# A change to a kernel

A Trainium2 kernel in raw Bass. Each change is traced through the code before it is run; then its result is given, and at the end why.

## The inputs

From the reference program:

~~~python
kernel_name = 'mk_decoder_preln_d1_seqx_r8_92bb44'
~~~

The reference program's inputs, by name, type and shape:

~~~text
x: float32 [8, 256, 256]
ctx_1024: float32 [8, 64, 128]
mask_BxS2_bf1: bool [8, 64]
L0_attn_weight_qkv: float32 [3072, 256]
L0_attn_weight_proj: float32 [256, 2048]
L0_xattn_Wq: float32 [256, 2048]
L0_xattn_Wk: float32 [128, 1024]
L0_xattn_Wv: float32 [128, 1024]
L0_xattn_Wo: float32 [2048, 256]
L0_ffn_gate_kernel: float32 [256, 8]
L0_ffn_w0_kernel: float32 [8, 256, 512]
L0_ffn_w1_kernel: float32 [8, 256, 512]
L0_ffn_wo_kernel: float32 [8, 512, 256]
~~~

## The kernel

This version passes the check below. Parts that the changes do not touch are left out, as marked.

~~~python
import math
from contextlib import ExitStack
import concourse.bass as bass
from concourse import mybir
F32 = mybir.dt.float32
F32R = mybir.dt.float32r
BF16 = mybir.dt.bfloat16
I32 = mybir.dt.int32
U8 = mybir.dt.uint8
ALU = mybir.AluOpType
ACT = mybir.ActivationFunctionType
AX_X = mybir.AxisListType.X
P = 128
EPS = 1e-5
NEG = -1e30
# ... lines 16 to 24 left out
def keep_busy(pe, out, square, times):
    for _ in range(times):
        pe.matmul(out, square, square, start=True, stop=True, skip_group_check=True)
# ... lines 28 to 33 left out
class Banks:
# ... lines 35 to 42 left out
    def count(self, name):
        return self.at[name][1]
def self_attention(nc, cm, w_qkv, w_proj):
    S, HID, NT, D, HC = cm.S, cm.HID, cm.NT, P, cm.HC
    NH = w_proj.shape[1]
    NKV = (w_qkv.shape[2] // D - NH) // 2
    QPG = NH // NKV
    PAIRS, TP, TT = cm.PAIRS, cm.TP, cm.TT
    SCALE = float(D) ** -0.5
    UNITS = 2 * NH
    GROUPS = UNITS // QPG
    ALL = PAIRS * UNITS
    CW = P + 2 * P
    AFTER = 9
    LAG = 3
    x_all, ident, bank = cm.x_all, cm.ident, cm.bank
    hole, wide, high_end = cm.Room(cm, "a", cm.Z_AT, cm.KEEP_AT), cm.Room(cm, "a", cm.W_AT + 16384, cm.WO_AT), \
        cm.Room(cm, "a", cm.WO_AT + 4096, cm.END)
    def sem(name):
        return cm.sems.enter_context(nc.semaphore("a_" + name))
    nobody = hole.tile("nobody", [P, cm.ROW])
    causal = hole.tile("causal", [P, CW])
    prob = hole.tile("prob", [P, 3, CW])
    negmax = hole.tile("negmax", [P, 4, 2])
    rowsum = hole.tile("rowsum", [P, 4, 2])
    rinv = hole.tile("rinv", [P, 4, 2])
# ... lines 69 to 108 left out
    masked_ready, exp_done = sem("masked_ready"), sem("exp_done")
    rinv_ready, prob_ready = sem("rinv_ready"), sem("prob_ready")
    y_full, x_updated = [sem("y_full0"), sem("y_full1")], [sem("x_updated0"), sem("x_updated1")]
    first = [(("xt", 0, 0), "q"), (("xt", 0, 1), "t"), (("k", 0, 0), "o0"), (("q", 0, 0, 0), "o1"),
             (("q", 0, 0, 1), "y0"), (("q", 0, 0, 2), "q")]
# ... lines 114 to 186 left out
    def attention_sync(sp):
        sp.dma_start(x_all[:, 0:TT, :], x_v[:, 0:TT, :]).then_inc(x_loaded, 16)
        for n in PIECES:
            sp.dma_start(staged[n], view[n]).then_inc(w_loaded[n], 16)
        sp.dma_start(x_all[:, TT:, :], x_v[:, TT:, :]).then_inc(x_rest_loaded, 16)
# ... lines 192 to 197 left out
        sp.dma_start(cm.out[NT * P:, :], nobody[:, 0:HID]).then_inc(cm.cleared, 16)
        last = ("xt", PAIRS - 1, 1)
        sp.wait_ge(full[banks.bank(last)], banks.count(last))
        cm.load_cross_keys(sp)
    def attention_gpsimd(pool):
        pool.memset(ident[:], 0.0).then_inc(ident_made, 1)
# ... lines 204 to 209 left out
        for at in (0, 2 * P):
            pool.affine_select(out=causal[:, at:at + P], in_=causal[:, at:at + P], compare_op=ALU.is_ge,
                               fill=NEG, base=0, pattern=[[-1, P]], channel_multiplier=1)\
# ... lines 213 to 222 left out
        for s in range(2, ALL + 2):
            u = s - 2
            pool.wait_ge(rinv_ready, u + 1)
            for i, (a, b) in enumerate(((0, P), (P, CW))):
                pool.tensor_tensor(prob[:, u % 3, a:b], prob[:, u % 3, a:b],
                                   rinv[:, u % 4, i:i + 1].to_broadcast([P, b - a]), ALU.mult)\
                    .then_inc(prob_ready, 1)
            if s % UNITS == 14 and s // UNITS + 1 < PAIRS:
                power(s // UNITS + 1)
    def attention_scalar(act, tail):
        def high(name):
            n = banks.bank(name)
            dst, width = dst_of(name)
            src = bank[n][:, 0:width]
            if name[0] == "q":
                src = by_block(name)[:, :, 1, :]
            elif len(dst.hi.shape) == 3:
                src = src.rearrange("p (a b) -> p a b", a=dst.hi.shape[1])
            act.wait_ge(full[n], banks.count(name))
            act.activation(dst.hi, src, ACT.Copy).then_inc(half[n], 1)
            if name[0] in ("q", "k"):
                act.activation(first_block(name), by_block(name)[:, :, 0, :], ACT.Copy).then_inc(half[n], 1)
        def split_hi(n):
            act.wait_ge(w_loaded[n], 16)
            act.activation(part[n].hi, staged[n], ACT.Copy).then_inc(w_hi, 1)
        def exponential(u):
            act.wait_ge(masked_ready, 2 * (u + 1))
            if u >= 3:
                act.wait_ge(full["t"], banks.count(("t", u - 3)))
            for i, (a, b) in enumerate(((0, P), (P, CW))):
                act.activation(prob[:, u % 3, a:b], masked[:, u % 2, a:b], ACT.Exp, scale=-1.0,
                               bias=negmax[:, u % 4, i:i + 1],
                               accum_out=rowsum[:, u % 4, i:i + 1]).then_inc(exp_done, 1)
# ... lines 256 to 279 left out
    def attention_vector(dve, tail):
        def low(name):
            n = banks.bank(name)
            dst, width = dst_of(name)
            src = bank[n][:, 0:width]
            if name[0] == "q":
                src = by_block(name)[:, :, 1, :]
            elif len(dst.lo.shape) == 3:
                src = src.rearrange("p (a b) -> p a b", a=dst.lo.shape[1])
            dve.wait_ge(half[n], halves(n, name))
            dve.tensor_tensor(dst.lo, src, dst.hi.bitcast(F32), ALU.subtract).then_inc(free[n], 1)
# ... lines 291 to 294 left out
        def stats(p, t):
            dve.bn_stats(ln_stats[:, t, :], x_all[:, p * TT + t, :]).then_inc(stats_done, 1)
# ... lines 297 to 302 left out
        def normalize(p, t):
            dve.wait_ge(rstd_ready, p + 1)
            dve.tensor_scalar(xn[:, t, :], x_all[:, p * TT + t, :], ln_mv[:, t, 0:1], ln_rstd[:, t:t + 1],
                              ALU.subtract, ALU.mult).then_inc(xn_ready, 1)
        def invert(u):
            dve.wait_ge(exp_done, 2 * (u + 1))
            dve.reciprocal(rinv[:, u % 4, :], rowsum[:, u % 4, :]).then_inc(rinv_ready, 1)
        def residual(p, b):
            dve.wait_ge(y_full[b], p + 1)
            xt = x_all[:, p * TT + 2 * b:p * TT + 2 * b + 2, :]
            dve.tensor_tensor(xt, bank[("y0", "y1")[b]][:].rearrange("p (t k) -> p t k", t=2), xt, ALU.add)\
                .then_inc(x_updated[b], 1)
# ... lines 315 to 329 left out
        for s in range(STEPS):
# ... lines 331 to 335 left out
            if s < ALL:
                n = banks.bank(("s", s))
                dve.wait_ge(full[n], banks.count(("s", s)))
# ... lines 339 to 366 left out
    def attention_tensor(pe, tail):
        def wait_free(name):
            n, count = banks.at[name]
# ... lines 370 to 374 left out
            else:
                pe.wait_ge(free[n], count - 1)
        def copied(name):
            n, count = banks.at[name]
            pe.wait_ge(free[n], count)
        def fill(name):
            what, p = name[0], name[1]
            n = banks.bank(name)
            wait_free(name)
            if what == "xt":
                for t in range(TT):
                    ins = pe.transpose(bank[n][:, t * P:(t + 1) * P], xn[:, t, name[2] * P:(name[2] + 1) * P],
                                       ident[:])
            elif what == "v":
                t = name[2]
                for c in range(HC):
                    ins = mm3(pe, bank[n][:], xnT[:, c, t * P:(t + 1) * P], WqkvT[:, c, V_AT:Q_AT],
                              c == 0, c == HC - 1)
            else:
                col = K_AT + name[2] * D if what == "k" else Q_AT + (QPG * name[2] + name[3]) * D
                for c in range(HC):
                    ins = mm3(pe, bank[n][:], WqkvT[:, c, col:col + D], xnT[:, c, :], c == 0, c == HC - 1)
            ins.then_inc(full[n], 1)
        def scores(u):
            p, g, b, i = unit(u)
            n = banks.bank(("s", u))
            wait_free(("s", u))
            if b == 0:
                copied(("q", p, g, i))
                if i == 0:
                    copied(("k", p, g))
            pe.matmul(bank[n][:, 0:P], q_first[:, i, b, :], k_first[:, g, b, :], start=True, stop=True,
                      skip_group_check=True)
            mm3(pe, bank[n][:, P:CW], qT[:, i, b, :], kT[:, g, b * S:b * S + S], True, True).then_inc(full[n], 1)
        def transposes(u):
            pe.wait_ge(prob_ready, 2 * (u + 1))
            wait_free(("t", u))
            for j in range(3):
                ins = pe.transpose(bank["t"][:, j * P:(j + 1) * P], prob[:, u % 3, j * P:(j + 1) * P], ident[:])
            ins.then_inc(full["t"], 1)
# ... lines 415 to 488 left out
    def projected(eng):
        last = max((s for s in range(ALL) if fill_at(s)))
        eng.wait_ge(full[banks.bank(fill_at(last))], banks.count(fill_at(last)))
    def transposed(eng):
        eng.wait_ge(full["t"], banks.count(("t", ALL - 1)))
    def summed(eng):
        eng.wait_ge(full["o1"], banks.count(("o", GROUPS * PAIRS - 1, 1)))
# ... lines 496 to 501 left out
        self.at, self.last, self.counts = {}, {}, {}
# ... lines 503 to 506 left out
        self.last[bank] = name
# ... lines 508 to 525 left out
def cross_and_experts(nc, cm, mask, Wq, Wk, Wv, Wo, gate, w0, w1, we):
    HID, NT, HC, PAIRS, TP, TT, S = cm.HID, cm.NT, cm.HC, cm.PAIRS, cm.TP, cm.TT, cm.S
    D = P
    S2 = mask.shape[1]
    NH = Wq.shape[1]
    NG = Wk.shape[1] // D
    KP = 2 * S2
    SCALE = float(D) ** -0.5
# ... lines 534 to 536 left out
    x_all, ident, bank, slots, out = cm.x_all, cm.ident, cm.bank, cm.slots, cm.out
# ... lines 538 to 540 left out
    ROW = cm.ROW
# ... lines 542 to 549 left out
    GROUPS = [(p * TT, TT) for p in range(PAIRS - 1)] + [(NT - TT, TT // 2), (NT - TT // 2, TT // 2)]
    GL = len(GROUPS) - 1
    group_of = {first + i: g for g, (first, n) in enumerate(GROUPS) for i in range(n)}
    def sem(name):
        return cm.sems.enter_context(nc.semaphore("b_" + name))
# ... lines 555 to 563 left out
    early = room(wo_room.at, wo_room.at + NG * KP * 4)
# ... lines 565 to 572 left out
    prob = room(cm.PROB_AT, cm.END).tile("prob", [P, 2, NH * S2])
    small = room(cm.SMALL_AT, cm.W_AT)
    bias_at = small.at
    bias = small.tile("bias", [P, PAIRS * KP], F32R)
# ... lines 577 to 579 left out
    rinv = small.tile("rinv", [P, 2, NH])
# ... lines 581 to 588 left out
    g_rstd = small.tile("g_rstd", [P, TT])
    g_shift = small.tile("g_shift", [P, TT])
    gate_w = small.tile("gate", [P, HC, E])
# ... lines 592 to 614 left out
    packed = [(zone_z, None), (zone_x, None), (zone_z, zone_y),
              (zone_x[:, 0:2, :], zone_x[:, 2:4, :]), (zone_n[:, 0:2, :], zone_n[:, 2:4, :])]
    rowsT_at = [cm.X_AT, cm.X_AT + pair_bytes, cm.XN_AT, cm.XN_AT, cm.PROB_AT + 64]
    rowsT = [room(at, cm.END).tile("rowsT%d" % g, [P, HC, n * P])
             for g, (at, (_, n)) in enumerate(zip(rowsT_at, GROUPS))]
# ... lines 620 to 622 left out
    before = late.tile("before", [P, E, E])
# ... lines 624 to 638 left out
    W_all = room(cm.W_AT, cm.WO_AT).tile("W", [P, 2 * E, 2, HC * MLP], F32R)
    W = Split(W_all[:, :, 0, :], W_all[:, :, 1, :])
    We = room(cm.WO_AT, cm.PT_HI_AT).tile("We", [P, E, MC, HID])
    rows = room(cm.Z_AT, cm.SMALL_AT).tile("rows", [P, ROWBUFS, ROW])
    loop = room(cm.PT_HI_AT, cm.XN_AT)
    xT = loop.split("xT", [P, 2, HC, P])
    y = loop.tile("y", [P, 2, HID])
# ... lines 646 to 651 left out
    free = {n: sem("free_" + n) for n in bank if n != "y0"}
    wo_loaded, wv_loaded, gate_loaded = sem("wo_loaded"), sem("wv_loaded"), sem("gate_loaded")
    consts = sem("consts")
    mask_ready, share_ready = sem("mask_ready"), sem("share_ready")
    ctx_masked = sem("ctx_masked")
# ... lines 657 to 662 stand in the diff
    g_shift_ready, rows_packed, rows_again = sem("g_shift_ready"), sem("rows_packed"), sem("rows_again")
    x_stored, ids_ready = sem("x_stored"), sem("ids_ready")
    routed, taken_ready, gap_ready, gap_exp = sem("routed"), sem("taken_ready"), sem("gap_ready"), sem("gap_exp")
    first_weight, second_weight, pos_ready = sem("first_weight"), sem("second_weight"), sem("pos_ready")
    sofar_ready = sem("sofar_ready")
    scattered = [sem("scattered%d" % g) for g in range(len(GROUPS))]
# ... lines 669 to 677 left out
    H0_BANKS, H1_BANKS, XT_BANK, IT_BANK, Y_BANK = ("q", "t"), ("s0", "s1"), "o0", "o1", "y0"
# ... lines 679 to 682 left out
    start = [("v", 0, 0), ("v", 0, 1)] + [("vw", 0, g) for g in range(3)] + \
            [("xt", 0, c) for c in range(HC)] + [("vw", 0, g) for g in range(3, NG)]
    def fills_at(p, t, part):
        fills = []
        if p + 1 < PAIRS:
            fills = [(name[0], p + 1) + name[1:] for name in {
                (0, 0): [], (0, 1): [], (1, 0): [("k", 0), ("v", 0)], (1, 1): [("k", 1), ("v", 1)],
                (2, 0): [("vw", g) for g in range(2)], (2, 1): [("vw", g) for g in range(2, NG // 2)],
                (3, 0): [("xt", c) for c in range(HC)] + [("m", i) for i in range(3)],
# ... lines 692 to 694 left out
        if 1 <= p < PAIRS and (t, part) == (2, 0):
            fills = [("rt", p - 1, c) for c in range(HC)] + fills
        if 1 <= p < PAIRS and (t, part) == ((3, 0) if p + 1 < PAIRS else (2, 1)):
            fills = [("gate", p - 1, 0)] + fills
# ... lines 699 to 708 left out
    def fills_first(p, t):
        return p + 1 < PAIRS or (p, t) == (PAIRS - 1, 0)
    def early_fills(p, t):
        return [name for part in range(2) for name in fills_at(p, t, part) if name[0] not in ("rt", "rank")]
    def late_fills(p, t):
        return [name for part in range(2) for name in fills_at(p, t, part) if name[0] in ("rt", "rank")]
    def packs_at(p, t):
        return p - 1 if 1 <= p < PAIRS and t == 1 else GL - 1 if (p, t) == (PAIRS - 1, 3) else None
# ... lines 717 to 720 left out
    def places_at(p, t):
        if 2 <= p < PAIRS and t == 0:
            return p - 2
        return GL - 2 if (p, t) == (PAIRS - 1, 3) else None
    def second_at(p, t):
        return p - 2 if 2 <= p < PAIRS and t == 2 else None
    def again_by(g):
        return sum(n for (_, n), (_, b) in zip(GROUPS[:g + 1], packed) if b is not None)
    def earlier_tile(p, t, by):
        q = p * TT + t - by
        return divmod(q, TT) if 0 <= q < PAIRS * TT else None
    SLOTS = [(p, t) for p in range(PAIRS) for t in range(TT)] + [(PAIRS, 0), (PAIRS, 1)]
# ... lines 733 to 782 left out
    def count(q, j, c=0):
        return j + c if q is None else q * UNROLL + (j + c)
    def wait(eng, sem, q, j, c):
        if q is not None or j + c > 0:
            eng.wait_ge(sem, count(q, j, c))
# ... lines 788 to 800 left out
    with nc.Block() as block:
        @block.sync
        def _(sp):
# ... lines 804 to 808 left out
            sp.dma_start(gate_w[:], gate.rearrange("(c p) e -> p c e", p=P)).then_inc(gate_loaded, 16)
# ... lines 810 to 829 left out
            sp.wait_ge(shifted, 2 * NT)
# ... lines 831 to 834 left out
            sp.wait_ge(x_stored, 16 * GL)
# ... lines 836 to 850 left out
        def _(pool):
# ... lines 852 to 859 left out
            def group_power(g):
                n = GROUPS[g][1]
                if g > 0:
                    pool.wait_ge(rows_packed, sum(m for _, m in GROUPS[:g]))
                pool.wait_ge(g_var_ready, g + 1)
                pool.tensor_tensor(g_rstd[:, 0:n], g_var[:, 0:n], minus_half[:, 0:n], ALU.pow).then_inc(g_rstd_ready, 1)
            def store_x(g):
# ... lines 867 to 870 left out
                pool.dma_start(out[first * P:(first + n) * P, :].rearrange("(t p) k -> p t k", p=P),
                              x_all[:, first:first + n, :]).then_inc(x_stored, 16)
            def ids(g):
# ... lines 874 to 876 left out
                if g == 1:
                    pool.wait_ge(full[order.bank(("gate", 0, 0))], order.full(("gate", 0, 0)))
                if g == 2:
                    pool.wait_ge(scattered[0], 16 * 2 * TT)
                    pool.wait_ge(full[order.bank(("gate", 1, 0))], order.full(("gate", 1, 0)))
                if g == GL - 1:
                    pool.wait_ge(scattered[1], 16 * 2 * TT)
                if g == GL:
                    for last in (("t", PAIRS - 1, TT - 2, 1), ("gate", GL - 1, 0)):
                        pool.wait_ge(full[order.bank(last)], order.full(last))
# ... lines 887 to 891 left out
            def scatter(g, k, of=None):
                first, n = GROUPS[g]
                if k == 0:
                    pool.wait_ge(pos_ready, g + 1)
                    pool.wait_ge(ids_ready, ids_by[g])
                    pool.wait_ge(first_weight, g + 1)
                    pool.wait_ge(rows_packed, first + n)
                else:
                    pool.wait_ge(second_weight, g + 1)
                    if packed[g][1] is not None:
                        pool.wait_ge(rows_again, again_by(g))
                rows_of = packed[g][k] if packed[g][k] is not None else packed[g][0]
                for t in of or range(n):
                    pool.indirect_dma_start(slots[:, :], bass.IndirectOffsetOnAxis(pos_i[:, g, k, t:t + 1], 0),
                                            rows_of[:, t, :], None).then_inc(scattered[g], 16)
# ... lines 907 to 911 left out
            pool.affine_select(earlier[:], ones[:], pattern=[[1, P]], base=-1, channel_multiplier=-1,
                               compare_op=ALU.is_ge, fill=0.0).then_inc(consts, 1)
            ids(0)
            for p, t in SLOTS:
# ... lines 916 to 926 left out
                              allow_small_or_imprecise_dtypes=True).then_inc(late_consts, 1)
                    pool.iota(steps_of[:], pattern=[[0, E], [P, NT]], base=0, channel_multiplier=0,
                              allow_small_or_imprecise_dtypes=True).then_inc(late_consts, 1)
                    pool.wait_ge(late_consts, 3)
                    pool.memset(steps_of[:, :, 0:1], -1.0).then_inc(late_consts, 1)
# ... lines 932 to 947 stand in the diff
            scatter(GL - 2, 1, range(0, 3))
            ids(GL)
            group_power(GL)
            scatter(GL - 2, 1, range(3, TT))
            for g in (GL - 1, GL):
                for k in range(2):
                    scatter(g, k)
            store_x(GL)
            pool.wait_ge(x_stored, 16 * len(GROUPS))
# ... lines 957 to 963 left out
        def _(act):
            def high(name):
                n, who = order.bank(name), order.who(name)
                if who == "dve":
                    return
                dst, src = dst_of(name)
                if name[0] == "rt" and name[1] < 2 and name[2] == 0:
                    act.wait_ge(x_stored, 16 * (name[1] + 1))
                if name[0] == "gate" and name[1] > 0:
                    act.wait_ge(taken_ready, name[1])
                if name == ("v", 0, 0):
                    act.wait_ge(mask_ready, 2)
                    act.wait_ge(share_ready, 1)
                act.wait_ge(full[n], order.full(name))
                act.activation(dst.hi if who == "both" else dst, src, ACT.Copy)\
                    .then_inc(half[n] if who == "both" else free[n], 1)
            def pack(g):
                first, n = GROUPS[g]
                if g == 0:
                    act.wait_ge(cm.cleared, 32)
                if g == 2:
                    act.wait_ge(scattered[0], 16 * 2 * TT)
# ... lines 986 to 996 stand in the diff
                    act.wait_ge(rows_packed, first + i + 1)
                    act.activation(packed[g][1][:, i, 0:HID], packed[g][0][:, i, 0:HID], ACT.Copy).then_inc(rows_again, 1)
            def exp_gap(g):
                n = GROUPS[g][1]
                act.wait_ge(gap_ready, g + 1)
                act.activation(gap[:, 0:n], gap[:, 0:n], ACT.Exp).then_inc(gap_exp, 1)
            def split_hi(*of):
                for i in of:
                    act.wait_ge(w_loaded[i // 2], 32)
                    act.activation(W.hi[:, i, :], W.lo[:, i, :].bitcast(F32), ACT.Copy).then_inc(w_hi, 1)
            def tile_highs(p, t):
                if earlier_tile(p, t, 1):
                    for j in range(2):
                        high(("t",) + tuple(earlier_tile(p, t, 1)) + (j,))
            def tail_highs(s):
                for name in tail.get(s, []):
                    high(name)
            cm.attention_scalar(act, tail_highs)
            act.wait_ge(consts, 2)
# ... lines 1016 to 1055 stand in the diff
                if j == 0 and q is None:
                    copy_hi(None, 0)
                act.wait_ge(h0_full, count(q, j, 1))
                act.activation(sil[:, j % 2, :], bank[H0_BANKS[j % 2]][:], ACT.Silu).then_inc(silu_done, 1)
                if q is not None or j > 0:
# ... lines 1061 to 1063 left out
                if q is None and 2 * j + 6 < 2 * E:
                    split_hi(2 * j + 6, 2 * j + 7)
            def copy_it(q, j):
                act.wait_ge(it_full, count(q, j, 1))
                act.activation(interT[:, j % 2, :, :].rearrange("p c n -> p (c n)"), bank[IT_BANK][:], ACT.Copy)\
                    .then_inc(it_copied, 1)
            def copy_hi(q, j):
                act.wait_ge(xt_full, count(q, j, 1))
                act.activation(xT.hi[:, j % 2, :, :].rearrange("p c n -> p (c n)"), bank[XT_BANK][:, 0:HC * P],
# ... lines 1073 to 1076 left out
        def _(dve):
            step = Steps()
            def low(name):
                n = order.bank(name)
                if order.who(name) == "both":
                    dst, src = dst_of(name)
                    dve.wait_ge(half[n], order.half(name))
                    dve.tensor_tensor(dst.lo, src, dst.hi.bitcast(F32), ALU.subtract).then_inc(free[n], 1)
# ... lines 1085 to 1089 left out
            def tile(p, t):
                return x_all[:, p * TT + t, :]
# ... lines 1092 to 1100 left out
            def normalize(p):
                dve.wait_ge(rstd_ready, p + 1)
                for t in range(TT):
                    dve.tensor_scalar(xn[:, t, :], tile(p, t), ln_mv[:, t, 0:1], ln_rstd[:, t:t + 1],
                                      ALU.subtract, ALU.mult).then_inc(xn_ready, 1)
            def softmax_shift(p, t):
                q, heads = p * TT + t, NH // 2
                for j in range(2):
                    n = order.bank(("s", p, t, j))
                    dve.wait_ge(full[n], order.full(("s", p, t, j)))
                    dve.tensor_reduce(rowmax[:, t % 2, j * heads:(j + 1) * heads],
                                      bank[n][:].rearrange("p (h s) -> p h s", s=S2), AX_X, ALU.max)\
                        .then_inc(max_ready, 1)
                if earlier_tile(p, t, 2):
                    for j in range(2):
                        at = ("t",) + tuple(earlier_tile(p, t, 2)) + (j,)
                        dve.wait_ge(full[order.bank(at)], order.full(at))
                for j in range(2):
                    n = order.bank(("s", p, t, j))
                    dve.wait_ge(max_ready, 2 * q + j + 1)
                    dve.tensor_tensor(
                        prob[:, t % 2, j * HALF:(j + 1) * HALF].rearrange("p (h s) -> p h s", s=S2),
                        bank[n][:].rearrange("p (h s) -> p h s", s=S2),
                        rowmax[:, t % 2, j * heads:(j + 1) * heads].unsqueeze(2).to_broadcast([P, heads, S2]),
                        ALU.subtract).then_inc(shifted, 1)
            def softmax_sum(p, t):
                q = p * TT + t
                dve.wait_ge(exp_done, q + 1)
                dve.tensor_reduce(rowsum[:, t % 2, :], prob[:, t % 2, :].rearrange("p (h s) -> p h s", s=S2),
# ... lines 1130 to 1135 stand in the diff
                dve.tensor_tensor(tile(p, t), bank[n][:, 0:HID], tile(p, t), ALU.add).then_inc(y_added, 1)
            def group_stats(p, t):
                q = p * TT + t
                g = group_of[q]
                first, n = GROUPS[g]
                dve.wait_ge(y_added, q + 1)
                dve.bn_stats(g_stats[:, q - first, :], tile(p, t)).then_inc(g_stats_done, 1)
                if q == first + n - 1:
                    dve.wait_ge(g_stats_done, 2 * first + n)
                    for i in range(n):
                        dve.bn_aggr(g_mv[:, i, :], g_stats[:, i, :]).then_inc(g_stats_done, 1)
                    dve.wait_ge(g_stats_done, 2 * (first + n))
                    dve.tensor_scalar(g_var[:, 0:n], g_mv[:, 0:n, 1], EPS, None, ALU.add).then_inc(g_var_ready, 1)
            def group_shift(g):
                n = GROUPS[g][1]
                dve.wait_ge(g_rstd_ready, g + 1)
                dve.scalar_tensor_tensor(g_shift[:, 0:n], g_mv[:, 0:n, 0], -1.0, g_rstd[:, 0:n], ALU.mult, ALU.mult)\
                    .then_inc(g_shift_ready, 1)
            def pack(g):
                first, n = GROUPS[g]
                dve.wait_ge(g_rstd_ready, g + 1)
                for i in range(n):
                    dve.tensor_scalar(packed[g][0][:, i, 0:HID], x_all[:, first + i, :], g_mv[:, i, 0:1],
                                      g_rstd[:, i:i + 1], ALU.subtract, ALU.mult).then_inc(rows_packed, 1)
            def pick_two(g):
                first, n = GROUPS[g]
                hot, lg, wk_ = onehot[:, :, 0:n, :], logits[:, 0:n, :], work[:, 0:n, :]
                def wide(a):
                    return a.unsqueeze(2).to_broadcast([P, n, E])
                at = ("gate", g, 0)
# ... lines 1166 to 1188 left out
            def place_rows(g):
# ... lines 1190 to 1195 left out
                dve.wait_ge(full[order.bank(("rank", g, 0))], order.full(("rank", g, 0)))
                dve.scalar_tensor_tensor(slot, experts[:, 0:n, :], float(REGION),
                                         b[:, 0:n * E].rearrange("p (t e) -> p t e", e=E),
                                         ALU.mult, ALU.add).then_inc(placed, 1)
                dve.wait_ge(routed, step.n)
                dve.reciprocal(packed[g][0][:, :, WEIGHT], gap_plus[:, 0:n]).then_inc(first_weight, 1)
                dve.wait_ge(placed, order.free(("rank", g, 0)))
# ... lines 1203 to 1224 left out
            def weigh_again(g):
                dve.wait_ge(scattered[g], 16 * TT)
                dve.tensor_copy(packed[g][0][:, :, WEIGHT], second[:]).then_inc(second_weight, 1)
            def tile_table():
# ... lines 1229 to 1231 left out
                dve.wait_ge(x_stored, 16 * (GL - 1))
# ... lines 1233 to 1245 left out
                dve.scalar_tensor_tensor(base[:], experts[:, 0, :], float(REGION // P), start_of[:], ALU.mult, ALU.subtract)\
                    .then_inc(routed, step.one())
                by_tile = numbers[:].unsqueeze(2).to_broadcast([P, TILES, E])
                dve.tensor_tensor(begun[:], start_of[:].unsqueeze(1).to_broadcast([P, TILES, E]), by_tile, ALU.is_le)\
                    .then_inc(routed, step.one())
                dve.wait_ge(routed, step.n)
                dve.tensor_tensor(passed[:], end_of[:].unsqueeze(1).to_broadcast([P, TILES, E]), by_tile, ALU.is_le)\
                    .then_inc(routed, step.one())
                dve.tensor_tensor(place[:], base[:].unsqueeze(1).to_broadcast([P, TILES, E]), by_tile, ALU.add)\
# ... lines 1255 to 1260 left out
                dve.scalar_tensor_tensor(place[:], place[:], float(-EMPTY // P), begun[:], ALU.add, ALU.mult)\
# ... lines 1262 to 1265 left out
                dve.tensor_scalar(row_of[:], row_f[:], float(P), float(EMPTY), ALU.mult, ALU.add).then_inc(table_ready, 1)
            def tile_lows(p, t):
                if earlier_tile(p, t, 1):
                    for j in range(2):
                        low(("t",) + tuple(earlier_tile(p, t, 1)) + (j,))
            def tail_lows(s):
                if s == MASK_AT:
# ... lines 1273 to 1275 left out
                    dve.tensor_tensor(ctxT[:], ctxT[:], keep[:], ALU.mult).then_inc(ctx_masked, 1)
                for name in tail.get(s, []):
                    low(name)
            cm.attention_vector(dve, tail_lows)
            layer_norm_stats(0)
            mean_and_variance(0)
            dve.tensor_scalar(bias[:], keep[:], -1.0, -NEG, ALU.add, ALU.mult).then_inc(mask_ready, 1)
# ... lines 1283 to 1330 stand in the diff
                        mean_and_variance(p + 1)
                    if t == 1:
                        normalize(p + 1)
                if places_at(p, t) is not None:
# ... lines 1335 to 1340 stand in the diff
            place_rows(GL)
            tile_table()
            dve.wait_ge(table_ready, 2)
            split_lo(0, 1, 2, 3, 4, 5)
            def copy_lo(q, j):
                dve.wait_ge(xt_hi, count(q, j, 1))
                dve.tensor_tensor(xT.lo[:, j % 2, :, :].rearrange("p c n -> p (c n)"), bank[XT_BANK][:, 0:HC * P],
                                  xT.hi[:, j % 2, :, :].rearrange("p c n -> p (c n)").bitcast(F32),
                                  ALU.subtract).then_inc(xt_lo, 1)
            def copy_y(q, j):
                dve.wait_ge(y_full, count(q, j, 1))
                wait_added(dve, q, j, -1)
                dve.tensor_scalar(y[:, j % 2, :], bank[Y_BANK][:, 0:HID], rows[:, j % ROWBUFS, WEIGHT:WEIGHT + 1],
                                  None, ALU.mult).then_inc(y_copied, 1)
            def run(q, j):
# ... lines 1356 to 1359 left out
                dve.wait_ge(h1_full, count(q, j, 1))
                dve.wait_ge(silu_done, count(q, j, 1))
                dve.tensor_tensor(inter[:, j % 2, :], bank[H1_BANKS[j % 2]][:], sil[:, j % 2, :], ALU.mult)\
# ... lines 1363 to 1370 left out
        def _(pe):
            def wait_free(name):
# ... lines 1373 to 1375 left out
                elif prior[0] == "s":
                    pe.wait_ge(shifted, 2 * (prior[1] * TT + prior[2]) + prior[3] + 1)
# ... lines 1378 to 1383 left out
            def fill(name):
# ... lines 1385 to 1428 left out
            def transpose_rows(g, i, b):
                first, n = GROUPS[g]
                pe.wait_ge(rows_packed, first + n)
# ... lines 1432 to 1447 left out
            def ranks(g, b):
# ... lines 1449 to 1454 left out
                if g > 0:
                    pe.wait_ge(sofar_ready, g)
                    pe.matmul(b[:, 0:n * E].rearrange("p (t e) -> p t e", e=E), ones[:],
                              sofar[:].unsqueeze(1).to_broadcast([P, n, E]), start=False, stop=False,
# ... lines 1459 to 1463 left out
            def counts(b):
                first, n = GROUPS[GL]
# ... lines 1466 to 1470 left out
            def scores(p, t):
                if (p, t) == (0, 0):
                    pe.wait_ge(mask_ready, 2)
                    pe.wait_ge(share_ready, 1)
                if t == 0:
                    for c in range(HC):
                        copied(("xt", p, c))
                    for i in range(NM):
                        copied(("m", p, i))
                b = t // 2
                for j in range(2):
                    n = order.bank(("s", p, t, j))
                    wait_free(("s", p, t, j))
                    for c in range(HC):
                        mm3(pe, bank[n][:], xnT[:, c, t * P:(t + 1) * P],
                            M[:, c, b, 8 * j:8 * j + 8, :].view("p h s -> p (h s)"), c == 0, False)
                    at = p * KP + b * S2
                    masked = bias[:, at:at + S2].unsqueeze(1).to_broadcast([P, NH // 2, S2])
# ... lines 1489 to 1495 stand in the diff
                    for i in range(4):
                        at = (4 * j + i) * P
                        ins = pe.transpose(bank[n][:, i * P:(i + 1) * P], prob[:, t % 2, at:at + P], ident[:])
                    ins.then_inc(full[n], 1)
            def outputs(p, t):
                b = t // 2
                n = order.bank(("y", p, t))
                wait_free(("y", p, t))
                for j in range(2):
                    copied(("t", p, t, j))
                if t == 0:
                    for g in range(NG):
                        copied(("vw", p, g))
                for j in range(NJ):
                    ins = mm3(pe, bank[n][:, 0:HID], pT[:, t % 2, j, :], VW[p % 2][:, j, b, :], j == 0, j == NJ - 1)
                ins.then_inc(full[n], 1)
            def tail_fills(s):
                for name in tail.get(s, []):
                    if name == ("k", 0, 0):
                        pe.wait_ge(ctx_masked, 1)
                    fill(name)
# ... lines 1517 to 1546 stand in the diff
                pe.wait_ge(rows_loaded[j % ROWBUFS], 16 * n if q is None else q * 16 + 16 * n)
                wait(pe, xt_lo, q, j, 0)
                for c in range(HC):
                    ins = pe.transpose(bank[XT_BANK][:, c * P:(c + 1) * P], rows[:, j % ROWBUFS, c * P:(c + 1) * P],
                                       ident[:])
                ins.then_inc(xt_full, 1)
            def expert(q, j):
                return pe.value_load(expert_of[0:1, bass.ds(count(q, j), 1)], min_val=0, max_val=E - 1)
            def hidden(q, j, e, half_of, banks, done):
                for c in range(HC):
                    w = Split(*[a[:, bass.ds(e * 2 + half_of, 1), c * MLP:(c + 1) * MLP]
                                .rearrange("p a n -> p (a n)") for a in (W.hi, W.lo)])
                    ins = mm3(pe, bank[banks[j % 2]][:], xT[:, j % 2, c, :], w, c == 0, c == HC - 1)
                ins.then_inc(done, 1)
            def it(q, j):
                pe.wait_ge(inter_done, count(q, j, 1))
                for m in range(MC):
                    ins = pe.transpose(bank[IT_BANK][:, m * P:(m + 1) * P], inter[:, j % 2, m * P:(m + 1) * P],
                                       ident[:])
                ins.then_inc(it_full, 1)
            def outputs_of(q, j, e):
                pe.wait_ge(it_copied, count(q, j, 1))
                wait(pe, y_copied, q, j, 0)
                for m in range(MC):
                    w = We[:, bass.ds(e, 1), m, :].rearrange("p a n -> p (a n)")
                    ins = pe.matmul(bank[Y_BANK][:, 0:HID], interT[:, j % 2, m, :], w,
# ... lines 1573 to 1581 left out
            def run(q, j):
                e = held_expert(q, j)
                pe.wait_ge(xt_lo, count(q, j, 1))
# ... lines 1585 to 1617 left out
def decoder_layer(nc, x, ctx_in, mask, w_qkv, w_proj, Wq, Wk, Wv, Wo, gate, w0, w1, wo, out):
# ... lines 1619 to 1621 left out
    cm.B, cm.S, cm.HID = x.shape
    cm.HC = cm.HID // P
    cm.NT = cm.B * cm.S // P
    cm.PAIRS = cm.B // 2
    cm.TP = 2 * cm.S
    cm.TT = cm.TP // P
    cm.ROW = cm.HID + 2
    E, tokens = w0.shape[0], cm.NT * P
    packed = cm.TT * cm.ROW * 4
# ... lines 1631 to 1642 left out
    with ExitStack() as ctx:
        cm.sems = ctx
        cm.bank = {n: ctx.enter_context(nc.psum_tensor("bank_" + n, [P, 512], F32))
                   for n in ("q", "t", "s0", "s1", "o0", "o1", "y0", "y1")}
        cm.x_all = Room(cm, "x", cm.X_AT, cm.IDENT_AT).tile("all", [P, cm.NT, cm.HID])
        cm.ident = Room(cm, "x", cm.IDENT_AT, cm.CTX_AT).tile("ident", [P, P])
        cm.slots = nc.dram_tensor("slots", [E * tokens + P, cm.ROW], F32).ap()
# ... lines 1650 to 1704 left out
~~~

## The check

Each version is built for the chip and then run in the instruction-level simulator with its race detector on. The run must end, and the outputs must be finite and agree with the reference within bounds. A version can fail by a data race, a semaphore race, a deadlock, NaN or inf, wrong values, a read of memory that it has not written, or a refusal by the build. The simulator fills memory that was never written with NaN and refuses most reads of bytes that still belong to an earlier tile.

## Change 1, to the kernel above

~~~diff
--- before.py
+++ after.py
@@ -657,6 +657,7 @@
     stats_done, var_ready, rstd_ready, xn_ready = sem("stats_done"), sem("var_ready"), sem("rstd_ready"), sem("xn_ready")
     max_ready, shifted, exp_done = sem("max_ready"), sem("shifted"), sem("exp_done")
     sum_ready, rinv_ready, prob_ready = sem("sum_ready"), sem("rinv_ready"), sem("prob_ready")
+    last_prob_ready = sem("last_prob_ready")
     y_done = full["y0"]
     y_added = sem("y_added")
     g_stats_done, g_var_ready, g_rstd_ready = sem("g_stats_done"), sem("g_var_ready"), sem("g_rstd_ready")
@@ -932,16 +933,17 @@
                 elif packs_at(p, t) is not None:
                     if packs_at(p, t) == GL - 1:
                         ids(GL - 1)
+                        scatter(GL - 2, 0)
                     group_power(packs_at(p, t))
                     store_x(packs_at(p, t))
-                if p < PAIRS:
+                if p < PAIRS and (p, t) != (PAIRS - 1, 3):
                     pool.wait_ge(rinv_ready, q + 1)
                     pr = prob[:, t % 2, :].rearrange("p (h s) -> p h s", s=S2)
                     pool.tensor_tensor(pr, pr, rinv[:, t % 2, :].unsqueeze(2).to_broadcast([P, NH, S2]), ALU.mult)\
                         .then_inc(prob_ready, 1)
                 if t == 0 and p + 1 < PAIRS:
                     power(p + 1)
-                if places_at(p, t) is not None:
+                if places_at(p, t) is not None and places_at(p, t) < GL - 2:
                     scatter(places_at(p, t), 0)
                 if second_at(p, t) is not None:
                     scatter(second_at(p, t), 1)
@@ -986,11 +988,9 @@
                 if g == 3:
                     act.wait_ge(scattered[1], 16 * 2 * TT)
                 act.wait_ge(g_shift_ready, g + 1)
-                for rows_of, done in zip(packed[g], (rows_packed, rows_again)):
-                    if rows_of is not None:
-                        for i in range(n):
-                            act.activation(rows_of[:, i, 0:HID], x_all[:, first + i, :], ACT.Identity,
-                                           scale=g_rstd[:, i:i + 1], bias=g_shift[:, i:i + 1]).then_inc(done, 1)
+                for i in range(n):
+                    act.activation(packed[g][0][:, i, 0:HID], x_all[:, first + i, :], ACT.Identity,
+                                   scale=g_rstd[:, i:i + 1], bias=g_shift[:, i:i + 1]).then_inc(rows_packed, 1)
             def pack_again(g):
                 first, n = GROUPS[g]
                 for i in range(n):
@@ -1016,40 +1016,41 @@
             act.activation(share_r[:], share[:], ACT.Copy).then_inc(share_ready, 1)
             for name in start:
                 high(name)
-            for p, t in SLOTS:
-                if (p, t) == (PAIRS - 1, 2):
-                    for name in fills_at(p, t, 0):
-                        high(name)
-                    tile_highs(p, t)
+            def exponential(p, t):
+                act.wait_ge(shifted, 2 * (p * TT + t + 1))
+                act.activation(prob[:, t % 2, :], prob[:, t % 2, :], ACT.Exp, scale=SCALE).then_inc(exp_done, 1)
+            for p, t in SLOTS[:-4]:
                 early = early_fills(p, t) if fills_first(p, t) else []
                 for name in early[:4 if t == 1 else 2]:
                     high(name)
-                if p < PAIRS:
-                    act.wait_ge(shifted, 2 * (p * TT + t + 1))
-                    act.activation(prob[:, t % 2, :], prob[:, t % 2, :], ACT.Exp, scale=SCALE).then_inc(exp_done, 1)
+                exponential(p, t)
                 if places_at(p, t) is not None:
                     exp_gap(places_at(p, t))
-                if (p, t) == (PAIRS, 1):
-                    exp_gap(GL - 1)
-                    pack_again(GL)
-                if fills_first(p, t):
-                    for name in early[4 if t == 1 else 2:] + late_fills(p, t):
-                        high(name)
-                    tile_highs(p, t)
-                else:
-                    if (p, t) != (PAIRS - 1, 2):
-                        for name in fills_at(p, t, 0):
-                            high(name)
-                        if t < 3:
-                            tile_highs(p, t)
-                    for name in fills_at(p, t, 1):
-                        high(name)
-                    if t == 3:
-                        tile_highs(p, t)
+                for name in early[4 if t == 1 else 2:] + late_fills(p, t):
+                    high(name)
+                tile_highs(p, t)
                 if packs_at(p, t) is not None:
                     pack(packs_at(p, t))
-                if (p, t) == (PAIRS, 0):
-                    split_hi(0, 1)
+            last = PAIRS - 1
+            exponential(last, 2)
+            for c in range(HC):
+                high(("rt", GL - 2, c))
+            tile_highs(last, 2)
+            high(("gate", GL - 2, 0))
+            pack_again(GL - 2)
+            tile_highs(last, 3)
+            exp_gap(GL - 2)
+            exponential(last, 3)
+            split_hi(0, 1)
+            tile_highs(PAIRS, 0)
+            pack(GL - 1)
+            high(("rt", GL - 1, 0))
+            pack_again(GL - 1)
+            high(("gate", GL - 1, 0))
+            exp_gap(GL - 1)
+            pack_again(GL)
+            high(("rt", GL, 0))
+            high(("gate", GL, 0))
             exp_gap(GL)
             split_hi(2, 3, 4, 5)
             def run(q, j):
@@ -1130,6 +1131,11 @@
                                   AX_X, ALU.add).then_inc(sum_ready, 1)
                 dve.wait_ge(sum_ready, q + 1)
                 dve.reciprocal(rinv[:, t % 2, :], rowsum[:, t % 2, :]).then_inc(rinv_ready, 1)
+                if (p, t) == (PAIRS - 1, 3):
+                    dve.wait_ge(rinv_ready, q + 1)
+                    pr = prob[:, t % 2, :].rearrange("p (h s) -> p h s", s=S2)
+                    dve.tensor_tensor(pr, pr, rinv[:, t % 2, :].unsqueeze(2).to_broadcast([P, NH, S2]), ALU.mult)\
+                        .then_inc(last_prob_ready, 1)
             def residual(p, t):
                 n = order.bank(("y", p, t))
                 dve.wait_ge(full[n], order.full(("y", p, t)))
@@ -1283,48 +1289,25 @@
             normalize(0)
             for name in start:
                 low(name)
-            for p, t in SLOTS:
-                if p < PAIRS:
-                    softmax_shift(p, t)
-                if fills_first(p, t):
-                    early = early_fills(p, t)
-                    for name in early[:4]:
-                        low(name)
-                    softmax_sum(p, t)
-                    if second_at(p, t) is not None:
-                        weigh_again(second_at(p, t))
-                    for name in early[4:]:
-                        low(name)
-                    if earlier_tile(p, t, 2):
-                        residual(*earlier_tile(p, t, 2))
-                        group_stats(*earlier_tile(p, t, 2))
-                    tile_lows(p, t)
-                    if packs_at(p, t) is not None:
-                        group_shift(packs_at(p, t))
-                else:
-                    if earlier_tile(p, t, 2):
-                        residual(*earlier_tile(p, t, 2))
-                        group_stats(*earlier_tile(p, t, 2))
-                    if p < PAIRS:
-                        if t < 3:
-                            softmax_sum(p, t)
-                        if second_at(p, t) is not None:
-                            weigh_again(second_at(p, t))
-                        for name in fills_at(p, t, 0):
-                            low(name)
-                        if (p, t) == (PAIRS - 1, 3):
-                            tile_lows(p, t)
-                        if t == 3:
-                            softmax_sum(p, t)
-                    if t < 3:
-                        tile_lows(p, t)
-                    if packs_at(p, t) is not None:
-                        group_shift(packs_at(p, t))
-                    if p < PAIRS:
-                        for name in fills_at(p, t, 1):
-                            low(name)
-                    if t == 3 and p < PAIRS - 1:
-                        tile_lows(p, t)
+            for p, t in SLOTS[:-3]:
+                softmax_shift(p, t)
+                early = early_fills(p, t) if fills_first(p, t) else []
+                if not fills_first(p, t):
+                    residual(*earlier_tile(p, t, 2))
+                    group_stats(*earlier_tile(p, t, 2))
+                for name in early[:4]:
+                    low(name)
+                softmax_sum(p, t)
+                if second_at(p, t) is not None:
+                    weigh_again(second_at(p, t))
+                for name in early[4:]:
+                    low(name)
+                if fills_first(p, t) and earlier_tile(p, t, 2):
+                    residual(*earlier_tile(p, t, 2))
+                    group_stats(*earlier_tile(p, t, 2))
+                tile_lows(p, t)
+                if packs_at(p, t) is not None:
+                    group_shift(packs_at(p, t))
                 if p + 1 < PAIRS:
                     if t == 0:
                         layer_norm_stats(p + 1)
@@ -1335,6 +1318,20 @@
                     place_rows(places_at(p, t))
                 if picks_at(p, t) is not None:
                     pick_two(picks_at(p, t))
+            last = PAIRS - 1
+            softmax_shift(last, 3)
+            place_rows(GL - 2)
+            tile_lows(last, 3)
+            softmax_sum(last, 3)
+            residual(last, 1)
+            group_stats(last, 1)
+            tile_lows(PAIRS, 0)
+            group_shift(GL - 1)
+            residual(last, 2)
+            group_stats(last, 2)
+            residual(last, 3)
+            group_stats(last, 3)
+            pick_two(GL - 1)
             pack(GL)
             place_rows(GL - 1)
             pick_two(GL)
@@ -1489,7 +1486,10 @@
                     pe.matmul(bank[n][:].rearrange("p (h s) -> p h s", s=S2), share_r[:], masked,
                               start=False, stop=True, skip_group_check=True).then_inc(full[n], 1)
             def transposes(p, t):
-                pe.wait_ge(prob_ready, p * TT + t + 1)
+                if (p, t) == (PAIRS - 1, 3):
+                    pe.wait_ge(last_prob_ready, 1)
+                else:
+                    pe.wait_ge(prob_ready, p * TT + t + 1)
                 for j in range(2):
                     n = order.bank(("t", p, t, j))
                     wait_free(("t", p, t, j))
@@ -1517,30 +1517,36 @@
             cm.attention_tensor(pe, tail_fills)
             for name in start:
                 fill(name)
-            for p, t in SLOTS:
-                if p < PAIRS:
-                    scores(p, t)
+            for p, t in SLOTS[:-3]:
+                scores(p, t)
                 if fills_first(p, t):
                     for name in early_fills(p, t):
                         fill(name)
                 if earlier_tile(p, t, 2):
                     outputs(*earlier_tile(p, t, 2))
-                if fills_first(p, t):
-                    for name in late_fills(p, t):
-                        fill(name)
-                    if earlier_tile(p, t, 1):
-                        transposes(*earlier_tile(p, t, 1))
-                else:
-                    for name in fills_at(p, t, 0):
-                        fill(name)
-                    if t < 3 and earlier_tile(p, t, 1):
-                        transposes(*earlier_tile(p, t, 1))
-                    if (p, t) == (PAIRS, 1):
-                        keep_busy(pe, bank[IT_BANK][:, 0:P], ident[:], 16)
+                for name in late_fills(p, t) if fills_first(p, t) else fills_at(p, t, 0):
+                    fill(name)
+                if earlier_tile(p, t, 1):
+                    transposes(*earlier_tile(p, t, 1))
+                if not fills_first(p, t):
                     for name in fills_at(p, t, 1):
                         fill(name)
-                    if t == 3:
-                        transposes(*earlier_tile(p, t, 1))
+            last = PAIRS - 1
+            transposes(last, 2)
+            scores(last, 3)
+            fill(("rank", GL - 2, 0))
+            outputs(last, 1)
+            outputs(last, 2)
+            transposes(last, 3)
+            fill(("rt", GL - 1, 0))
+            outputs(last, 3)
+            fill(("gate", GL - 1, 0))
+            fill(("rank", GL - 1, 0))
+            keep_busy(pe, bank[IT_BANK][:, 0:P], ident[:], 8)
+            fill(("rt", GL, 0))
+            fill(("gate", GL, 0))
+            fill(("rank", GL, 0))
+            fill(("count", GL, 0))
             keep_busy(pe, bank[IT_BANK][:, 0:P], ident[:], 44)
             def xt(q, j):
                 n = j // ROWBUFS + 1
~~~

### Trace

1. The diff, hunk by hunk.
   - Semaphores: adds `last_prob_ready`.
   - Pool: `scatter(GL - 2, 0)` moves ahead of `group_power(GL - 1)` in slot (PAIRS-1, 3), and the softmax multiply of that slot is dropped.
   - ACT `pack`: writes only `packed[g][0]`; the second copy is left to `pack_again`.
   - ACT schedule: the loop stops at `SLOTS[:-4]`, followed by a straight-line tail that moves `split_hi(0, 1)` and `pack(GL - 1)`.
   - DVE `softmax_sum`: the last tile is multiplied on DVE with `last_prob_ready`.
   - DVE schedule: the loop stops at `SLOTS[:-3]`, then a tail.
   - PE `transposes`: the last tile waits on the new semaphore.
   - PE schedule: a loop and a tail; `transposes(last, 2)` precedes `scores(last, 3)`; the first busy run is 8 long, between `rank` 3 and `rt` 4.

2. Sizes. The five entries of `packed` match GROUPS for PAIRS = 4, TT = 4, NT = 16: (0,4), (4,4), (8,4), (12,2), (14,2), so GL = 4. SLOTS has 18 entries. `SLOTS[:-4]` ends at (3,1), and `SLOTS[:-3]` ends at (3,2). ACT continues with `exponential(last, 2)`; DVE and PE continue with tile (3,3). No tile is skipped: exponentials 0..13 in the loop, then (3,2) and (3,3).

3. New multiply. Is `rinv` read before it lands? `dve.wait_ge(rinv_ready, q + 1)` is 16, and the reciprocal just before makes the sixteenth increment. The exponential of `prob[:, 1]` is covered by `exp_done` 16, and the reduce that reads it by `sum_ready` 16. Is Pool still reading `rinv[:, 1]` for (3,1) when the reciprocal overwrites it? `softmax_shift(3, 3)` first waits for both `t` fills of (3,1), and those followed `prob_ready` 14. Closed. Both inputs are full-partition SBUF tiles, which is legal on VectorE.

4. `prob_ready` now ends at 15. The printed waits ask for p*4+t+1, at most 15 for (3,2); (3,3) waits for `last_prob_ready` 1, met by its single increment. No printed line asks for 16.

5. Second copies. `again_by` gives 4, 6, 8 for groups 2, 3, 4. ACT issues `pack_again(2)`, `pack_again(3)`, `pack_again(4)` in that order, making 4, 2, 2 increments. Each copy waits `rows_packed` first+i+1: 9..12, 13..14, 15..16. Could `zone_z` be overwritten before the copy? Groups 3 and 4 pack into `zone_x` and `zone_n`. For `zone_x[:, 2:4]`, `pack(3)` already waited `scattered[1]` for 128 on the same engine. Copies touch 0:HID, while the printed weight writes touch column WEIGHT. `scatter(2, 1)` waits `rows_again` 4. This closes.

6. Wait cycle, first part. PE in slot (3,2): `scores`, `outputs(3,0)`, `rt` 2, `transposes(3,1)`, `gate` 2, then `transposes(3,2)`. Does DVE reach rinv 15? In slot (3,2) it runs the shift, `residual(3,0)`, then `softmax_sum`, which needs ACT's `exponential(last, 2)`, the first tail line. Pool multiplies and gives `prob_ready` 15. ACT then copies `rt` 2, `t`(3,1), `gate` 2, in PE order. `pack_again(2)` needs only `rows_packed` 12 from slot (3,1). Then `t`(3,2).

7. Wait cycle, second part. `exp_gap(2)` needs the group 2 pick; old `places_at` puts the placement at (3,3), so the pick must come earlier, but `picks_at` is left out. Next `exponential(3,3)` needs `shifted` 32; DVE's `softmax_shift(3,3)` needs only `scores(3,3)`, which PE issues after `transposes(3,2)`. `place_rows(2)` waits for `rank` 2, which follows those scores. `tile_lows(last, 3)` frees `t`(3,2). `softmax_sum` gets `exp_done` 16. `outputs(3,1)` and `residual(3,1)` follow, then `outputs(3,2)`. `transposes(3,3)` gets `last_prob_ready`. No loop appears.

8. Wait cycle, third part. `residual(3,1)` is q = 13 = first+n-1 of group 3, so `g_var_ready` reaches 4. Pool at (3,3) runs `ids(3)`, `scatter(2, 0)` after `place_rows(2)`, then `group_power(3)` with `rows_packed` 12. DVE's `group_shift(3)` follows. ACT `pack(3)` gives `rows_packed` 14, PE does `rt` 3, `outputs(3,3)`, `gate` 3. Pool's `ids(4)` asks for `gate` 3, and `group_power(4)` for `g_var_ready` 5, which `group_stats(3,3)` makes before DVE's `pick_two(3)`. `pack(4)` then gets `g_rstd_ready` 5. ACT ends with `taken_ready` 4 from `pick_two(3)` for `gate` 4. The chain ends.

9. Reused statistics. Does `group_shift(3)` overwrite `g_shift` while ACT packs group 2? It waits `g_rstd_ready` 4, and `group_power(3)` waited `rows_packed` 12, the last such ACT read. For `g_rstd`, `group_power(4)` waits `rows_packed` 14, after the last ACT read of it for group 3.

10. Overlays. `rowsT[3]` shares XN_AT with `rowsT[2]`: ACT writes it after `high(("gate", 2, 0))`, which waited for the matmuls reading the former. `rowsT[4]` lies over `prob[:, 0]`; ACT's `tile_highs(last, 3)` has waited for the transposes of (3,2), its last reader. Both hold.

11. PSUM order. Does `transposes(3,2)` before `rank` 2 and `outputs(3,1)` break a bank's recorded order? The table of `order` is in lines left out and the diff does not alter them. If `t` had a bank in common with scores, `y` or `rank`, counts would disagree; printed code shows `y_done = full["y0"]` without a free semaphore for y0, so that bank serves outputs alone. The rest is not visible. The relative order within scores, within transposes and within outputs is kept.

12. `keep_busy` writes bank o1 between `rank` 3 and `rt` 4. If o1 holds `t`, `outputs(3,3)` has already waited for its copies to be freed; which names use o1 is left out. The 44-run after `count` stands as before.

13. `split_hi(0, 1)` now precedes `tile_highs(PAIRS, 0)`. It waits `w_loaded[0]`; the DMA's guards are partly left out. `outputs(3,3)`, which reads `VW[1]`, already came after it in the old order, so that buffer's b = 1 part was not under it. The printed SP wait for `x_stored` 64 is met by Pool's `store_x(3)`, which needs no `pack(3)`. No cycle is shown.

14. Removed `low` calls for `rt` and `gate` at (3,1) and later: in earlier pairs `rt` had no `low` in the passing code either, and `rowsT` and `logits` are plain tiles, so ACT alone frees them. No needed half is lost on printed evidence.

15. Weighing: no printed line shows a fault. The riskiest new access is the DVE multiply of `prob[:, 1]`, closed by `rinv_ready` 16 and `last_prob_ready`. The remaining risk is the unseen bank table, which would show as a deadlock. A pass is the forecast.

Verdict before the run: it passes the check (chance of passing: 69 in 100).

### Result

The version passed the check.

## Why change 1 passed

A near version failed with a data race:

~~~text
RaceCondition: Single-core race (core 0)
WRITE(b_g_rstd_117) without proper synchronization with prior op READ(b_g_rstd_117) which is Activation instruction #813, but this WRITE is only synchronized with Activation instructions through #812.
Prior Instruction I-2888 : ACT Activation out=[dt.float32@b_packed_x_137_set+516:[[1032, 128], [1, 256]]] in=[dt.float32@x_all_49_set+3072:[[4096, 128], [1, 256]], dt.float32@b_g_shift_118_set:[[4, 128], [1, 1]], dt.float32@b_g_rstd_117_set:[[4, 128], [1, 1]], 0] func=ActivationFunctionType.Identity  update:S[b_rows_again]++1
[cut]
~~~

From that version to this one:

~~~diff
--- before.py
+++ after.py
@@ -992,9 +992,4 @@
                     act.activation(packed[g][0][:, i, 0:HID], x_all[:, first + i, :], ACT.Identity,
                                    scale=g_rstd[:, i:i + 1], bias=g_shift[:, i:i + 1]).then_inc(rows_packed, 1)
-            def pack_second(g):
-                first, n = GROUPS[g]
-                for i in range(n):
-                    act.activation(packed[g][1][:, i, 0:HID], x_all[:, first + i, :], ACT.Identity,
-                                   scale=g_rstd[:, i:i + 1], bias=g_shift[:, i:i + 1]).then_inc(rows_again, 1)
             def pack_again(g):
                 first, n = GROUPS[g]
@@ -1043,5 +1038,5 @@
             tile_highs(last, 2)
             high(("gate", GL - 2, 0))
-            pack_second(GL - 2)
+            pack_again(GL - 2)
             tile_highs(last, 3)
             exp_gap(GL - 2)
@@ -1051,5 +1046,5 @@
             pack(GL - 1)
             high(("rt", GL - 1, 0))
-            pack_second(GL - 1)
+            pack_again(GL - 1)
             high(("gate", GL - 1, 0))
             exp_gap(GL - 1)
~~~

The easiest place to break was reuse of the statistics tile `g_rstd`. Pool's `group_power(g)` overwrites it after waits on `rows_packed` and `g_var_ready`; `rows_again` is not in that guard. ACT's second copies must therefore not read `g_rstd`, unless something else orders `group_power` after them. Here every ACT read of it lies in `pack`, whose activations increment `rows_packed`; `pack_again` copies `packed[g][0]` into `packed[g][1]` instead.

The near version used `pack_second`, which reads `g_rstd` and increments `rows_again`. Its flagged ACT read takes `x_all` at 3072 = 12 × 256 and writes `packed_x` at 516 = 2 × 258: tile 12 into `zone_x[:, 2:4]`, so `pack_second(GL - 1)`, first trip. The message does not print the writer; likely it is `group_power(GL)`. That waits `rows_packed` 14, and `ids(GL)` waits for `gate` 3. On ACT, neither of these, nor the `g_var_ready` 5 that `group_power(GL)` also waits for, needs anything after the `rt` 3 copy, and `pack_second(GL - 1)` comes right after that copy.

The old kernel also read `g_rstd` under `rows_again`, but inside `pack`, ahead of the `rt` copies. Likely the chain through `rt` 3 and `gate` 3 ordered it there. The rule, an overwrite must be ordered after every earlier read, comes from the message; the missing order comes from the code.

The trace in hindsight. Step 9 decided it: "`group_power(4)` waits `rows_packed` 14, after the last ACT read of it for group 3". The recount is 4 + 4 + 4 + 2 = 14. Step 5 adds that the second copies are `pack_again` calls, though it did not link them to `g_rstd`.

Step 2 has false words: "DVE and PE continue with tile (3,3)". PE's tail begins with `transposes(last, 2)`, as step 6 states. Step 7 says that `softmax_shift(3,3)` "needs only `scores(3,3)`"; it also waits for the `t` fills of (3,1), as step 3 states. PE issues those fills before these scores, so no cycle follows.

Steps 11 and 12 rested on the left-out bank table, step 7 on `picks_at`, step 13 on left-out lines of `store_x` and of the weight loads. The simulator run met no fault there; a chip run is not run.

To carry over. When a copy that reads a reused statistics tile is moved later on its engine or counted on another semaphore, check that the tile's next writer waits on something that follows that read.
